# A change to a kernel

A Trainium2 kernel in raw Bass. Each change is traced through the code before it is run; then its result is given, and at the end why.

## The inputs

From the reference program:

~~~python
kernel_name = 'mk_adj_preln_d2_adj_r2_6a01e2'
_drawn_inputs = setup_inputs
def setup_inputs(seed: int=0):
    np.random.seed(seed)
    _w = jnp.asarray
    def _rec_inputs():
        import jax
        import jax.numpy as jnp
        _gk = jax.random.key(seed)
        x = -0.0005207 + 1.001 * jax.random.normal(jax.random.fold_in(_gk, 1), (8192, 128), jnp.float32)
        _a = jax.random.bernoulli(jax.random.fold_in(_gk, 2), 0.000488281, (8192, 8192))
        _a = jnp.logical_or(_a, jnp.swapaxes(_a, -1, -2))
        _a = jnp.logical_or(_a, jnp.eye(8192, dtype=bool))
        adj = _a.astype(jnp.int32)
        return (x, adj)
    x, adj = _rec_inputs()
    def _L0_gnn_setup():
        import jax, jax.numpy as jnp
        import numpy as np
        ALPHA = 0.2
        NEG_INF = -9000000000000000.0
        key = jax.random.key(seed)
        k1, k2, k3, k4 = jax.random.split(key, 4)
        N, F_in, F_out = (4096, 128, 128)
        x = jax.random.normal(k1, (N, F_in), dtype=jnp.float32)
        adj = jax.random.randint(k2, (N, N), 0, 2, dtype=jnp.int32)
        W = jax.random.normal(k3, (F_in, F_out), dtype=jnp.float32) * (1.0 / np.sqrt(F_in))
        a = jax.random.normal(k4, (2 * F_out, 1), dtype=jnp.float32) * 0.05
        return {'x': x, 'adj': adj, 'W': W, 'a': a}
    _L0_gnn_all = _L0_gnn_setup()
    _L0_gnn_in = {k: v for k, v in _L0_gnn_all.items() if k in ('W', 'a')}
    del _L0_gnn_all
    def _L1_gnn_setup():
        import math
        import jax, jax.numpy as jnp
        import numpy as np
        N = 4096
        F_IN = 128
        F_OUT = 128
        key = jax.random.key(seed)
        ks = jax.random.split(key, 9)
        s = 1.0 / math.sqrt(F_IN)
        return {'x': jax.random.normal(ks[0], (N, F_IN), dtype=jnp.float32), 'adj': jax.random.randint(ks[1], (N, N), 0, 2, dtype=jnp.int32), 'Wq': jax.random.uniform(ks[2], (F_OUT, F_IN), jnp.float32, -s, s), 'bq': jax.random.uniform(ks[3], (F_OUT,), jnp.float32, -s, s), 'Wk': jax.random.uniform(ks[4], (F_OUT, F_IN), jnp.float32, -s, s), 'bk': jax.random.uniform(ks[5], (F_OUT,), jnp.float32, -s, s), 'Wv': jax.random.uniform(ks[6], (F_OUT, F_IN), jnp.float32, -s, s), 'bv': jax.random.uniform(ks[7], (F_OUT,), jnp.float32, -s, s)}
    _L1_gnn_all = _L1_gnn_setup()
    _L1_gnn_in = {k: v for k, v in _L1_gnn_all.items() if k in ('Wq', 'bq', 'Wk', 'bk', 'Wv', 'bv')}
    del _L1_gnn_all
    return {'x': x, 'adj': adj, 'L0_gnn_W': _L0_gnn_in['W'], 'L0_gnn_a': _L0_gnn_in['a'], 'L1_gnn_Wq': _L1_gnn_in['Wq'], 'L1_gnn_bq': _L1_gnn_in['bq'], 'L1_gnn_Wk': _L1_gnn_in['Wk'], 'L1_gnn_bk': _L1_gnn_in['bk'], 'L1_gnn_Wv': _L1_gnn_in['Wv'], 'L1_gnn_bv': _L1_gnn_in['bv']}
def setup_inputs(seed=0):
    import zlib
    import numpy as np
    out = dict(_drawn_inputs(seed))
    spreads = {}
    factors = {'L1_gnn_Wq': 4.857, 'L1_gnn_bq': 8.0, 'L1_gnn_Wk': 4.468, 'L1_gnn_bk': 8.0}
    for name, (base, spread) in spreads.items():
        noise = np.random.default_rng([zlib.crc32(name.encode()), seed]).standard_normal(out[name].shape)
        drawn = base * np.exp(spread * noise) if base else spread * noise
        out[name] = jnp.asarray(drawn.astype(out[name].dtype))
    for name, factor in factors.items():
        out[name] = (out[name] * factor).astype(out[name].dtype)
    return out
~~~

## The kernel

This version passes the check below. Parts that the changes do not touch are left out, as marked.

~~~python
from contextlib import ExitStack
import concourse.bass as bass
from concourse import mybir
P = 128
F32 = mybir.dt.float32
F16 = mybir.dt.float16
BF16 = mybir.dt.bfloat16
I32 = mybir.dt.int32
U32 = mybir.dt.uint32
U16 = mybir.dt.uint16
ALU = mybir.AluOpType
ACT = mybir.ActivationFunctionType
AX = mybir.AxisListType
NEG = -9000000000000000.0
ALPHA = 0.2
EPS = 1e-05
SEGS = 16
PLACE = 64
PARTS = 8
WORDS = 8 * PARTS
DEPTH = 3
ROUND = 1.5 * 2 ** 29
SLOTS = 24
REGULAR = 6
OVER = SLOTS - REGULAR
OWN = 1 + REGULAR
CHUNKS = 3
ROWS = OWN + CHUNKS
QCOLS = CHUNKS * 128
GROUP = 4
QUARTERS = 4
WIDTH = 132
LISTED = 129
DEALT = 155
def two_layer_graph_attention(nc, x, adj, W, a, Wq, bq, Wk, bk, Wv, bv, out):
    N, D = x.shape
    assert D == P and N == SEGS * 512
    T = N // P
    G = T // GROUP
    SCALE = float(D) ** -0.5
    DE = D + 1
    QUARTER = N // QUARTERS
    x_tiles = x.rearrange("(t p) d -> p t d", p=P)
    out_tiles = out.rearrange("(t p) d -> p t d", p=P)
    col = lambda v: v.rearrange("(p o) -> p o", o=1)
    table0 = nc.dram_tensor("table0", [N + 1, WIDTH], F32, kind="Internal").ap()
    table1 = nc.dram_tensor("table1", [N + 1, D], F32, kind="Internal").ap()
    with ExitStack() as ctx:
        ARENA = 53000
        arena = ctx.enter_context(nc.sbuf_tensor("arena", [P, ARENA], F32))
        psum = ctx.enter_context(nc.psum_tensor("psum", [P, 8, 512], F32))
        sem = lambda name: ctx.enter_context(nc.semaphore(name))
        top = [0]
        def place(shape, dt=F32):
            count = 1
            for n in shape:
                count *= n
            words = -(-count * (2 if dt in (BF16, F16, U16) else 4) // 4)
            words += words % 2
            v = arena[:, top[0]:top[0] + words]
            top[0] += words
            assert top[0] <= ARENA, top
            if dt != F32:
                v = v.bitcast(dt)
            v = v[:, 0:count]
            names = "abcd"[:len(shape)]
            if len(shape) > 1:
                v = v.rearrange(f"p ({' '.join(names)}) -> p {' '.join(names)}",
                                **{k: n for k, n in zip(names, shape)})
            return v
        X = place([T, D])
        ident = place([P])
        ones = place([DE])
        bvrow = place([D])
        mix = place([2, DE])
        mix_bias = place([2, DE])
        mix_col = place([2])
        proj = place([2, D])
# ... lines 79 to 90 left out
        pre_all = place([T])
        idx_all = place([T, ROWS - 1], U32)
        slot_all = place([T, CHUNKS])
        pad_all = place([T, 1 + SLOTS], BF16)
# ... lines 95 to 100 left out
        pad = place([GROUP, 1 + SLOTS])
        idx_now = place([GROUP, ROWS - 1], U32)
        owned_list = place([GROUP, CHUNKS, DEALT])
        owned = owned_list[:, :, :, 0:P]
        early = top[0]
        Gt = place([GROUP, ROWS, WIDTH])
        weighted = place([CHUNKS, P])
        acc_sb = place([2, WIDTH])
        l10 = place([2, ROWS])
        slot_e = place([2, CHUNKS, OVER])
        S = place([2, 1 + SLOTS])
        neg_max = place([2, 1])
        gap = place([2, CHUNKS])
        p10 = place([2, ROWS])
        rinv = place([2, 1])
        pos = place([2, D])
# ... lines 117 to 121 left out
        w_sb, wq_sb, wk_sb, wv_sb = (weights[:, n, :] for n in range(4))
        wk_bk = place([DE])
        cols = place([4])
        a1_c, a2_c, bq_c, bk_c = (cols[:, n:n + 1] for n in range(4))
# ... lines 126 to 136 left out
        wh_rows = place([4, 2, WIDTH])
        assert top[0] <= early + (GROUP * ROWS - 1) * WIDTH
        zeros = Gt[0:1, GROUP - 1, ROWS - 1, :]
        top[0] = layers
        ident16 = place([P], BF16)
# ... lines 142 to 147 left out
        part_c = place([WORDS])
        off_diag = place([2, P], BF16)
        words = place([2, 2, WORDS])
        moved = place([2 * WORDS])
        rounded = place([2 * WORDS])
        node_base = place([2 * WORDS])
        bits = place([2, 2 * WORDS])
        tops = place([DEPTH, 2 * WORDS])
        second = place([DEPTH - 1, 2, WORDS])
        cand = place([2, 72])
        cand2 = place([2, 72])
        is_listed = place([2, SLOTS])
        over16 = place([2], BF16)
        dealt = place([GROUP, DEALT])
        e10 = place([ROWS])
        s1_10 = place([GROUP, ROWS])
        picked = place([CHUNKS, OVER])
        node_q = place([CHUNKS])
        ww = place([D + 2])
        stage = place([GROUP, D])
        sums, counts, is_over, is_bare = (tops.rearrange("p n w -> p (n w)")[:, T * n:T * (n + 1)] for n in range(4))
        stats = place([GROUP, 6])
        m_gap = place([GROUP])
        m_sum = place([GROUP])
        m_var = place([GROUP])
        m_root = place([GROUP])
        m_sq = place([GROUP])
        m_rstd = place([GROUP])
        m_shift = place([GROUP])
        top[0] = layers
        h_col = place([2, P])
        u_row = place([GROUP, DE + P])
        prod = place([ROWS, DE])
        slots = place([OWN, DE])
        scaled_bias = place([DE])
        accn = place([2, D])
        accT = place([2, P])
        top[0] = common
        stats_w = place([T, 6])
        gap_w = place([T])
        mean_w = place([T])
        var_w = place([T])
        sd_w = place([T])
        rstd_w = place([T])
        shift_w = place([T])
        wH = place([T, D])
        wHT = place([N])
        wadj = place([QUARTERS, QUARTER], I32)
        wS = place([N])
        penalty = place([QUARTER])
        wPT = place([2, 512])
        wstage = place([GROUP, D])
        wrows = place([P])
        wUT = place([P])
        wcbias = place([1])
        wpmax = place([QUARTERS])
        wnmax = place([1])
        wrsum = place([1])
        wrrec = place([1])
        wAT = place([P])
        wz = place([D])
        wzneg = place([D])
        wzexp = place([D])
        wzpos = place([D])
        bank = lambda n: psum[:, n, :]
        V = [bank(0), bank(1)]
        deal_ps = [bank(2 + k)[:, 0:CHUNKS * DEALT].rearrange("p (c k) -> p c k", c=CHUNKS) for k in range(2)]
# ... lines 215 to 219 left out
        own_ps = [bank(k)[:, 0:CHUNKS * P].rearrange("p (c q) -> p c q", c=CHUNKS) for k in range(2)]
        uq_ps = [bank(2 + k)[:, 0:CHUNKS * DE].rearrange("p (c d) -> p c d", c=CHUNKS) for k in range(2)]
        h_col_ps = bank(7)[:, 0:P]
        u_ps = bank(7)[:, 128:128 + DE]
        accT_ps = [bank(4 + k)[:, 256:256 + P] for k in range(2)]
        o_ps = [bank(4 + k)[:, 384:384 + D] for k in range(2)]
# ... lines 226 to 271 left out
        rows_in = [sem(f"rows_in{k}") for k in range(GROUP)]
# ... lines 273 to 284 left out
        chained = sem("chained")
# ... lines 286 to 347 left out
        WCH = 512
        WCHUNKS = N // WCH
        PER_QUARTER = max(QUARTER // WCH, 1)
        WTILES = WCH // P
# ... lines 352 to 354 left out
        PICK, LATE, DONE = 3, 6, 7
        PAIRS = T // 2
        UNITS = T // 2
        def live(t, lag):
            return not isinstance(t, int) or 0 <= t - lag < T
        def at_least(eng, what, n):
            if not isinstance(n, int) or n > 0:
                eng.wait_ge(what, n)
        def unrolled(body, end):
            for g in range(end):
                body(g)
        def bodies(eng, body, lo, hi, end):
            for g in range(lo):
                body(g)
            with eng.Fori(lo, hi) as g:
                body(g)
            for g in range(hi, end):
                body(g)
        def counted(eng, n, body):
            body(0, True)
            with eng.Fori(1, n) as i:
                body(i, False)
        def groups(eng, body):
            body(0, True, G == 1)
            with eng.Fori(1, G - 1) as g:
                body(g, False, False)
            body(G - 1, False, True)
        one = lambda v: v.rearrange("p (o k) -> p o k", o=1)
        @block.sync
        def _(sp):
            for k in range(4):
                sp.dma_start(X[:, 16 * k:16 * k + 16, :], x_tiles[:, 16 * k:16 * k + 16, :]).then_inc(x_in[k], 16)
            def load_adj(tile, k, q):
                sp.dma_start(adj_sb[:, k, q, :], adj[bass.ds(tile * P, P), q * QUARTER:(q + 1) * QUARTER])\
                  .then_inc(adj_in[k][q], 16)
# ... lines 390 to 397 left out
            def load_self(v, k):
                sp.dma_start(Gt[:, k, 0, :], table0[bass.ds(v * P + 1, P), :]).then_inc(self_in[k], 16)
            def load_group(g):
                for b in range(GROUP):
# ... lines 402 to 427 left out
                    def load_whole(t, first):
                        for q in range(QUARTERS):
                            if layer or not first:
                                sp.wait_ge(w_adj_used[q], t + layer * T)
                            elif q == 0:
                                sp.wait_ge(w_x_again, 16)
                            sp.dma_start(wadj[:, q, :], adj[bass.ds(t * P, P), q * QUARTER:(q + 1) * QUARTER])\
                              .then_inc(w_adj_in[q], 16)
# ... lines 436 to 439 left out
            with sp.Else():
                sp.wait_ge(table1_in, 16 * G)
                def write_out(g):
                    sp.wait_ge(x_done, T + (g + 1) * GROUP)
                    sp.dma_start(out_tiles[:, bass.ds(g * GROUP, GROUP), :], X[:, bass.ds(g * GROUP, GROUP), :])\
                      .then_inc(out_written, 16)
                def own_rows(g):
                    for b in range(GROUP):
                        t = g * GROUP + b
                        sp.wait_ge(summed, T + t - 3)
                        sp.dma_start(Gt[:, b, 0, 0:D], table1[bass.ds(t * P + 1, P), :]).then_inc(self_in[b], 16)
                    if not isinstance(g, int) or g >= 2:
                        write_out(g - 2)
# ... lines 453 to 457 left out
        def _(pool):
            small = dict(channel_multiplier=0, allow_small_or_imprecise_dtypes=True)
            scratch_u, scratch_p, scratch_q = hT[:, 0, 0:P], h_rows.rearrange("p a b d -> p (a b d)"), mine[:, 0, :]
            nc.gpsimd.memset(ones[:, :], 1.0).then_inc(pool_consts, 1)
            pool.wait_ge(pool_consts, 1)
            nc.gpsimd.affine_select(out=ident[:, :], in_=ones[:, 0:P], compare_op=ALU.is_equal, fill=0.0, base=0,
                                    pattern=[[-1, P]], channel_multiplier=1).then_inc(pool_consts, 1)
            nc.gpsimd.affine_select(out=scratch_u, in_=ones[:, 0:P], compare_op=ALU.is_ge, fill=0.0, base=0,
                                    pattern=[[1, P]], channel_multiplier=-1).then_inc(pool_consts, 1)
            nc.gpsimd.memset(eps[:, :], EPS).then_inc(pool_consts, 1)
            nc.gpsimd.memset(ones16[:, :], 1.0).then_inc(pool_consts, 1)
            nc.gpsimd.memset(mix[:, 0, :], 0.0).then_inc(pool_consts, 1)
            nc.gpsimd.memset(mix_bias[:, 0, :], 0.0).then_inc(pool_consts, 1)
            nc.gpsimd.memset(obias[:, 0, :], 0.0).then_inc(pool_consts, 1)
            nc.gpsimd.memset(wh_rows[:, :, :, :], 1.0).then_inc(pool_consts, 1)
            nc.gpsimd.memset(Gt[:, GROUP - 1, ROWS - 1, :], 0.0).then_inc(pool_consts, 1)
            nc.gpsimd.iota(iota_over[:, :], pattern=[[1, OVER]], base=0, **small).then_inc(pool_consts, 1)
            nc.gpsimd.iota(part_c[:, :], pattern=[[PLACE, PARTS], [0, 8]], base=0, **small).then_inc(pool_consts, 1)
            nc.gpsimd.iota(scratch_p, pattern=[[0, PARTS], [1, PLACE]], base=0, **small).then_inc(pool_consts, 1)
            nc.gpsimd.iota(scratch_q, pattern=[[1, QCOLS]], base=0, **small).then_inc(pool_consts, 1)
            nc.gpsimd.iota(iota_q[:, :], pattern=[[P, CHUNKS]], base=0, channel_multiplier=1,
                           allow_small_or_imprecise_dtypes=True).then_inc(pool_consts, 1)
            pool.wait_ge(pool_consts, 15)
            pool.dma_start(table0[0:1, :], zeros).then_inc(zeros_in, 16)
            pool.dma_start(table1[0:1, :], zeros[:, 0:D]).then_inc(zeros_in, 16)
            for i in range(UNITS):
                pool.wait_ge(wh_kept, i + 1)
                pool.dma_start(table0[1 + 2 * P * i:1 + 2 * P * (i + 1), :].rearrange("(t p) d -> p t d", p=P),
                               wh_rows[:, i % 4, :, :]).then_inc(table0_in[i % 4], 16)
            for k in range(4):
                pool.wait_ge(table0_in[k], 16 * UNITS // 4)
            pool.wait_ge(zeros_in, 32)
            for v in range(T):
                if v >= GROUP:
                    pool.wait_ge(summed, v - 3)
                pool.wait_ge(idx_done, v + 1)
                for c in range(ROWS - 1):
                    pool.indirect_dma_start(Gt[:, v % GROUP, c + 1, :], None, table0,
                                            bass.IndirectOffsetOnAxis(idx_now[:, v % GROUP, c:c + 1], 0))\
                        .then_inc(rows_in[v % GROUP], 16)
            pool.wait_ge(flag_done, 1)
            whole = pool.value_load(flag[0:1, 0:1], min_val=0, max_val=1)
            with pool.If(whole > 0):
                for layer in range(2):
                    with pool.Fori(0, WCHUNKS) as i:
                        pool.wait_ge(w_h_done, (i + 1) * WTILES + layer * T)
                        nc.gpsimd.tensor_copy(wH[:, bass.ds(i * WTILES, WTILES), :], wstage[:, :, :]).then_inc(w_h_kept, 1)
                    pool.wait_ge(w_ht_done, (layer + 1) * WCHUNKS)
                    def copy_rows(i, first):
                        if layer or not first:
                            pool.wait_ge(w_u_done, i + layer * T)
                        nc.gpsimd.tensor_copy(wrows[:, :], wHT[:, bass.ds(i * P, P)]).then_inc(w_rows_done, 1)
                    counted(pool, T, copy_rows)
            with pool.Else():
                pool.wait_ge(summed, T)
                nc.gpsimd.memset(Gt[:, :, :, D:DE], 1.0).then_inc(ones_in_rows, 1)
                pool.wait_ge(ones_in_rows, 1)
                pool.wait_ge(table1_in, 16 * G)
                for t in range(T):
                    pool.wait_ge(summed, T + t - 3)
                    pool.wait_ge(idx_done, T + t + 1)
                    for c in range(ROWS - 1):
                        pool.indirect_dma_start(Gt[:, t % GROUP, c + 1, 0:D], None, table1,
                                                bass.IndirectOffsetOnAxis(idx_now[:, t % GROUP, c:c + 1], 0))\
                            .then_inc(rows_in[t % GROUP], 16)
        @block.vector
        def _(dve):
            dve.wait_ge(consts_in, 16 * 9)
            dve.wait_ge(pool_consts, 15)
            nc.vector.tensor_scalar(spread[:, 0, :], ones[:, 0:D], bq_c, None, ALU.mult).then_inc(spread_done, 1)
            nc.vector.tensor_scalar(spread[:, 1, :], ones[:, 0:D], a2_c, None, ALU.mult).then_inc(spread_done, 1)
            nc.vector.tensor_copy(wk_bk[:, 0:D], wk_sb).then_inc(spread_done, 1)
            nc.vector.tensor_copy(wk_bk[:, D:DE], bk_c).then_inc(spread_done, 1)
            nc.vector.tensor_copy(ident16[:, :], ident[:, :]).then_inc(dve_consts, 1)
            nc.vector.tensor_copy(upto[:, :], hT[:, 0, 0:P]).then_inc(dve_consts, 1)
# ... lines 533 to 542 left out
            DVE_CONSTS = 9 + SEGS
# ... lines 544 to 547 left out
            def hide_diag(tile, k):
                nc.vector.tensor_scalar(off_diag[:, k, :], ident16[:, :], neg_diag[:, bass.ds(tile, 1)], None, ALU.mult)\
                  .then_inc(off_done, 1)
# ... lines 551 to 554 left out
            dve.wait_ge(mixed, 1)
            nc.vector.tensor_copy(mix[:, 0, D:DE], bank(3)[:, 0:1]).then_inc(mixed_sb, 1)
            nc.vector.tensor_copy(mix_bias[:, 0, 0:D], bank(3)[:, 128:256]).then_inc(mixed_sb, 1)
            nc.vector.tensor_copy(mix[:, 1, :], bank(4)[:, 0:DE]).then_inc(mixed_sb, 1)
            nc.vector.tensor_copy(mix_bias[:, 1, :], bank(5)[:, 0:DE]).then_inc(mixed_sb, 1)
            nc.vector.tensor_copy(mix_col[:, 0:1], bank(3)[:, 1:2]).then_inc(mixed_sb, 1)
            nc.vector.tensor_copy(mix_col[:, 1:2], bank(3)[:, 2:3]).then_inc(mixed_sb, 1)
# ... lines 562 to 593 left out
            def keep_turned(i):
                dve.wait_ge(h_turned, i + 1)
                nc.vector.tensor_copy(hT[:, i % 2, :], bank(2 + i % 2)[:, 0:2 * P]).then_inc(hT_done, 1)
            def keep_rows(i):
                ps = bank(4 + i % 2)[:, 0:2 * (D + 2)].rearrange("p (n d) -> p n d", n=2)
                dve.wait_ge(wh_done, i + 1)
                nc.vector.tensor_copy(self_s1[:, 2 * i:2 * i + 2, 1], ps[:, :, D + 1]).then_inc(s1_kept, 1)
                at_least(dve, table0_in[i % 4], 16 * (i // 4))
                nc.vector.tensor_copy(wh_rows[:, i % 4, :, 0:D + 2], ps).then_inc(wh_kept, 1)
            def extract(t, b, n):
                if n == 0:
                    dve.wait_ge(packed, t + 1)
                ins = nc.vector.max(words[:, b // 2, b % 2, 8 * n:8 * n + 8], V[b % 2][:, PLACE * n:PLACE * (n + 1)])
                if n == PARTS - 1:
                    ins.then_inc(top_done, 1)
            DECODE = 11
            def decode(pair, k, tile):
                step = [0]
                def done(ins):
                    ins.then_inc(decoded, 1)
                    step[0] += 1
                def after(n):
                    dve.wait_ge(decoded, DECODE * pair + n)
# ... lines 617 to 662 left out
            def count(tile, r, pair):
                at = bass.ds(tile, 2)
                dve.wait_ge(list_top, SLOTS // 8 * (tile + 2))
                nc.vector.tensor_scalar(is_listed[:, :, :], dealt[:, r:r + 2, LISTED:LISTED + SLOTS], 0.0, None, ALU.is_gt)\
                  .then_inc(count_done, 1)
                dve.wait_ge(count_done, 3 * pair + 1)
                nc.vector.tensor_reduce(count_all[:, at], is_listed[:, :, :], AX.X, ALU.add).then_inc(count_done, 1)
                dve.wait_ge(count_done, 3 * pair + 2)
                nc.vector.tensor_scalar(over16[:, :], count_all[:, at], -float(REGULAR), 0.0, ALU.add, ALU.max)\
                  .then_inc(count_done, 1)
                nc.vector.tensor_copy(dealt[:, r:r + 2, P:DEALT:DEALT - 1 - P], self_s1[:, at, :]).then_inc(count_kept, 1)
            def split(tile, r, pair):
                at = bass.ds(tile, 2)
                dve.wait_ge(ends_done, pair + 1)
                nc.vector.tensor_tensor(dealt[:, r:r + 2, LISTED + SLOTS], ends_ps, over16[:, :], ALU.subtract).then_inc(split_done, 1)
                nc.vector.tensor_tensor(pre_all[:, at], ends_ps, over16[:, :], ALU.subtract).then_inc(split_done, 1)
                nc.vector.tensor_scalar(end_all[:, at], ends_ps, 1.0, None, ALU.mult).then_inc(split_done, 1)
            def mark(v, b, pair):
                dve.wait_ge(split_done, 3 * (pair + 1))
                nc.vector.tensor_scalar(from_end[:, :], iota16[:, :], end_all[:, bass.ds(v, 1)], None, ALU.is_ge)\
                  .then_inc(fe_done, 1)
                dve.wait_ge(fe_done, v + 1)
                nc.vector.scalar_tensor_tensor(out=mine[:, b, :], in0=iota16[:, :],
                                               scalar=dealt[:, b, LISTED + SLOTS:LISTED + SLOTS + 1], in1=from_end[:, :],
                                               op0=ALU.is_ge, op1=ALU.subtract).then_inc(mine_done, 1)
            PICK_STEPS = 10
            def pick(v, b):
# ... lines 690 to 692 left out
                def after(n):
                    dve.wait_ge(pick_done, PICK_STEPS * v + n)
                over = LISTED + REGULAR
                dve.wait_ge(owned_done, v + 1)
                nc.vector.tensor_tensor(slot_all[:, at, :], one(iota_q), one(ps[:, :, LISTED + SLOTS]), ALU.subtract)\
                  .then_inc(pick_done, 1)
                nc.vector.tensor_copy(s1_10[:, b, OWN:ROWS], ps[:, :, DEALT - 1]).then_inc(pick_done, 1)
                after(1)
                nc.vector.tensor_tensor(hot[:, b, :, :], one(iota_over).to_broadcast([P, CHUNKS, OVER]),
# ... lines 702 to 706 left out
                nc.vector.tensor_tensor(picked[:, :, :], hot[:, b, :, :], ps[:, :, over:LISTED + SLOTS], ALU.mult)\
                  .then_inc(pick_done, 1)
                nc.vector.tensor_scalar(s1_10[:, b, 0:OWN], ones[:, 0:OWN], dealt[:, b, DEALT - 1:DEALT], None, ALU.mult)\
                  .then_inc(pick_done, 1)
                after(5)
                nc.vector.tensor_reduce(node_q[:, :], picked[:, :, :], AX.X, ALU.add).then_inc(pick_done, 1)
                nc.vector.tensor_scalar(pad[:, b, :], dealt[:, b, P:LISTED + SLOTS], 0.0, NEG, ALU.is_le, ALU.mult)\
                  .then_inc(pick_done, 1)
# ... lines 715 to 720 left out
                nc.vector.tensor_copy(idx_all[:, at, :], idx_now[:, b:b + 1, :]).then_inc(pick_done, 1)
            cut_k = lambda w, k: w.rearrange("p (c o) -> p c o", o=1).to_broadcast([P, w.shape[1], k])
            def spread_scores(tt, k, r):
                dve.wait_ge(score_done, tt + 1)
                nc.vector.tensor_tensor(slot_e[:, k, :, :], hot[:, r, :, :], cut_k(l10[:, k, OWN:ROWS], OVER), ALU.mult)\
                  .then_inc(slot_e_done, 1)
            def score0(u, k, r, n):
                dve.wait_ge(rows_in[r], 16 * (ROWS - 1) * n)
                dve.wait_ge(self_in[r], 16 * n)
                nc.vector.tensor_tensor(e10[:, :], Gt[:, r, :, D], s1_10[:, r, :], ALU.add).then_inc(e_done, 1)
                dve.wait_ge(e_done, u + 1)
                nc.vector.scalar_tensor_tensor(out=l10[:, k, :], in0=e10[:, :], scalar=ALPHA, in1=e10[:, :],
                                               op0=ALU.mult, op1=ALU.max).then_inc(score_done, 1)
                spread_scores(u, k, r)
            def maxima(tt, k, r):
                nc.vector.tensor_tensor(S[:, k, 0:OWN], l10[:, k, 0:OWN], pad[:, r, 0:OWN], ALU.add).then_inc(s_done, 1)
                dve.wait_ge(scattered, tt + 1)
                nc.vector.tensor_tensor(S[:, k, OWN:], by_slot_ps[k], pad[:, r, OWN:], ALU.add).then_inc(s_done, 1)
                dve.wait_ge(s_done, 2 * tt + 2)
                nc.vector.tensor_reduce(neg_max[:, k, :], S[:, k, :], AX.X, ALU.max, negate=True).then_inc(max_done, 1)
            def below(tt, k):
                dve.wait_ge(max_spread, tt + 1)
                nc.vector.tensor_tensor(gap[:, k, :], l10[:, k, OWN:ROWS], max_ps[k], ALU.add).then_inc(gap_done, 1)
            def weigh(tt, k, r):
                dve.wait_ge(p_done, 2 * tt + 2)
                dve.wait_ge(owned_done, tt + 1)
                nc.vector.tensor_tensor(weighted[:, :, :], owned[:, r, :, :], cut_k(p10[:, k, OWN:ROWS], P), ALU.mult)\
                  .then_inc(weighted_done, 1)
            def add_slot(tt, k, r, c, width):
                if c:
                    dve.wait_ge(chained, OWN * tt + c)
                    nc.vector.scalar_tensor_tensor(out=acc_sb[:, k, 0:width], in0=Gt[:, r, c, 0:width], scalar=p10[:, k, c:c + 1],
                                                   in1=acc_sb[:, k, 0:width], op0=ALU.mult, op1=ALU.add).then_inc(chained, 1)
                else:
                    nc.vector.tensor_scalar(acc_sb[:, k, 0:width], Gt[:, r, 0, 0:width], p10[:, k, 0:1], None, ALU.mult)\
                      .then_inc(chained, 1)
            def add_slots(t, k, r):
                nc.vector.tensor_tensor(slots[:, :, :], Gt[:, r, 0:OWN, 0:DE], cut_k(p10[:, k, 0:OWN], DE), ALU.mult)\
                  .then_inc(chained, 1)
                dve.wait_ge(chained, OWN * T + 2 * t + 1)
                nc.vector.tensor_reduce(acc_sb[:, k, 0:DE], slots.rearrange("p c d -> p d c"), AX.X, ALU.add).then_inc(chained, 1)
            def total(tt, k, width):
                dve.wait_ge(acc_done, tt + 1)
                dve.wait_ge(chained, OWN * (tt + 1) if tt < T else OWN * T + 2 * (tt - T + 1))
                nc.vector.tensor_tensor(acc_sb[:, k, 0:width], acc_ps[k][:, 0:width], acc_sb[:, k, 0:width], ALU.add)\
                  .then_inc(summed, 1)
                dve.wait_ge(summed, tt + 1)
                nc.vector.reciprocal(rinv[:, k, :], acc_sb[:, k, width - 1:width]).then_inc(rinv_done, 1)
            def finish(w, tt, k):
                at = bass.ds(w, 1)
                at_least(dve, x_done, tt - 1)
                dve.wait_ge(post_done, tt + 1)
                nc.vector.scalar_tensor_tensor(out=y[:, k, :], in0=zexp[:, k, :], scalar=1.0, in1=pos[:, k, :],
                                               op0=ALU.min, op1=ALU.add).then_inc(y_done, 1)
                dve.wait_ge(y_done, tt + 1)
                nc.vector.scalar_tensor_tensor(out=X[:, at, :], in0=y[:, k:k + 1, :], scalar=-1.0, in1=X[:, at, :],
                                               op0=ALU.add, op1=ALU.add).then_inc(x_done, 1)
            def measure(w, b):
                dve.wait_ge(x_done, w + 1)
                nc.vector.bn_stats(stats[:, b, :], X[:, bass.ds(w, 1), :]).then_inc(stats_done, 1)
            def moments(g):
                def after(n):
                    dve.wait_ge(moment1, 9 * g + n)
                dve.wait_ge(stats_done, (g + 1) * GROUP)
                nc.vector.tensor_tensor(m_gap[:, :], stats[:, :, 1], stats[:, :, 4], ALU.subtract).then_inc(moment1, 1)
                nc.vector.tensor_tensor(m_sum[:, :], stats[:, :, 1], stats[:, :, 4], ALU.add).then_inc(moment1, 1)
                nc.vector.tensor_tensor(m_sq[:, :], stats[:, :, 2], stats[:, :, 5], ALU.add).then_inc(moment1, 1)
                after(1)
                nc.vector.scalar_tensor_tensor(out=m_gap[:, :], in0=m_gap[:, :], scalar=0.25, in1=m_gap[:, :],
                                               op0=ALU.mult, op1=ALU.mult).then_inc(moment1, 1)
                after(4)
                nc.vector.scalar_tensor_tensor(out=m_var[:, :], in0=m_sq[:, :], scalar=1.0 / D, in1=m_gap[:, :],
                                               op0=ALU.mult, op1=ALU.add).then_inc(moment1, 1)
            def polish(g):
                def after(n):
                    dve.wait_ge(moment1, 9 * g + n)
                dve.wait_ge(root_done, 2 * g + 2)
# ... lines 798 to 809 left out
            def survey(g):
                for b in range(GROUP):
                    t = g * GROUP + b
                    u, v, w = t - LATE, t - PICK, t - DONE
                    if b % 2 and live(t, 3):
                        split(t - 3, (t - 3) % GROUP, (t - 3) // 2)
                    if live(t, -1):
# ... lines 817 to 824 left out
                    for n in range(PARTS):
                        if n < OWN and live(t, DONE):
                            add_slot(w, w % 2, w % GROUP, n, D + 3)
                        if live(t, 0):
                            extract(t, b, n)
# ... lines 830 to 863 left out
            def judge():
                dve.wait_ge(mask_done, QUARTERS * T)
                dve.wait_ge(split_done, 3 * PAIRS)
                nc.vector.tensor_reduce(sums[:, :], sum_all[:, :, :], AX.X, ALU.add).then_inc(bad_done, 1)
                nc.vector.tensor_tensor(counts[:, :], count_all[:, :], self_s1[:, :, 0], ALU.add).then_inc(bad_done, 1)
                nc.vector.tensor_scalar(is_over[:, :], end_all[:, :], float(QCOLS), None, ALU.is_gt).then_inc(bad_done, 1)
# ... lines 870 to 872 left out
                dve.wait_ge(bad_done, 5)
                nc.vector.tensor_reduce(bad[:, 0:1], sums[:, :], AX.X, ALU.max).then_inc(bad_done, 1)
                nc.vector.tensor_reduce(bad[:, 1:2], is_over[:, :], AX.X, ALU.max).then_inc(bad_done, 1)
                nc.vector.tensor_reduce(bad[:, 2:3], is_bare[:, :], AX.X, ALU.max).then_inc(bad_done, 1)
                dve.wait_ge(bad_done, 8)
                nc.vector.tensor_reduce(bad_row[:, :], bad[:, :], AX.X, ALU.max).then_inc(bad_done, 1)
            unrolled(survey, 19)
            dve.wait_ge(flag_done, 1)
            whole = dve.value_load(flag[0:1, 0:1], min_val=0, max_val=1)
            with dve.If(whole > 0):
                def moments(nth):
                    with dve.Fori(0, T) as i:
                        dve.sem_inc(in_step, 1)
                        nc.vector.bn_stats(stats_w[:, bass.ds(i, 1), :], X[:, bass.ds(i, 1), :]).then_inc(w_stats_done, 1)
                    dve.wait_ge(w_stats_done, nth * T)
                    nc.vector.tensor_tensor(gap_w[:, :], stats_w[:, :, 1], stats_w[:, :, 4], ALU.subtract).then_inc(w_gap_done, 1)
                    nc.vector.tensor_tensor(mean_w[:, :], stats_w[:, :, 1], stats_w[:, :, 4], ALU.add).then_inc(w_mean_done, 1)
                    nc.vector.tensor_tensor(var_w[:, :], stats_w[:, :, 2], stats_w[:, :, 5], ALU.add).then_inc(w_var_done, 1)
                    dve.wait_ge(w_gap_done, 2 * nth - 1)
                    nc.vector.scalar_tensor_tensor(out=gap_w[:, :], in0=gap_w[:, :], scalar=0.25, in1=gap_w[:, :],
                                                   op0=ALU.mult, op1=ALU.mult).then_inc(w_gap_done, 1)
                    dve.wait_ge(w_gap_done, 2 * nth)
                    dve.wait_ge(w_var_done, 2 * nth - 1)
                    nc.vector.scalar_tensor_tensor(out=var_w[:, :], in0=var_w[:, :], scalar=1.0 / D, in1=gap_w[:, :],
                                                   op0=ALU.mult, op1=ALU.add).then_inc(w_var_done, 1)
                    dve.wait_ge(w_sd_done, nth)
                    nc.vector.reciprocal(rstd_w[:, :], sd_w[:, :]).then_inc(w_rstd_done, 1)
                    dve.wait_ge(w_rstd_done, nth)
                    dve.wait_ge(w_mean_done, nth)
                    nc.vector.scalar_tensor_tensor(out=shift_w[:, :], in0=mean_w[:, :], scalar=-0.5, in1=rstd_w[:, :],
                                                   op0=ALU.mult, op1=ALU.mult).then_inc(w_shift_done, 1)
                for layer in range(2):
# ... lines 905 to 913 left out
                    with dve.Fori(0, T) as i:
                        t = i + base
                        dve.wait_ge(w_u_done, t + 1)
                        nc.vector.tensor_scalar(wcbias[:, :], bank(7)[:, 0:1], mix_bias[:, layer, D:DE],
                                                1.0 if layer == 0 else SCALE, ALU.add, ALU.mult).then_inc(w_cbias_done, 1)
                        for q in range(QUARTERS):
                            piece = wS[:, q * QUARTER:(q + 1) * QUARTER]
# ... lines 921 to 936 left out
                        dve.wait_ge(w_masked, QUARTERS * t + QUARTERS)
                        nc.vector.tensor_reduce(wnmax[:, :], wpmax[:, :], AX.X, ALU.max).then_inc(w_pmax_done, 1)
                        dve.wait_ge(w_pmax_done, t + 1)
                        nc.vector.tensor_scalar(wnmax[:, :], wnmax[:, :], -1.0, None, ALU.mult).then_inc(w_nmax_done, 1)
# ... lines 941 to 957 left out
            with dve.Else():
                def publish(t, b):
                    nc.vector.tensor_copy(idx_now[:, b:b + 1, :], idx_all[:, bass.ds(t, 1), :]).then_inc(idx_done, 1)
                def prepare(t, b):
                    at = bass.ds(t, 1)
                    dve.wait_ge(mine_done, T + t)
                    nc.vector.tensor_scalar(from_end[:, :], iota16[:, :], end_all[:, at], None, ALU.is_ge).then_inc(fe_done, 1)
                    nc.vector.tensor_scalar(pad[:, b:b + 1, :], pad_all[:, at, :], 1.0, None, ALU.mult).then_inc(hot_done, 1)
                    nc.vector.tensor_tensor(hot[:, b, :, :], one(iota_over).to_broadcast([P, CHUNKS, OVER]),
                                            slot_all[:, at, :].rearrange("p o (c k) -> p (o c) k", k=1)
                                            .to_broadcast([P, CHUNKS, OVER]), ALU.is_equal).then_inc(hot_done, 1)
                    dve.wait_ge(fe_done, T + t + 1)
                    nc.vector.scalar_tensor_tensor(out=mine[:, b, :], in0=iota16[:, :], scalar=pre_all[:, at],
                                                   in1=from_end[:, :], op0=ALU.is_ge, op1=ALU.subtract).then_inc(mine_done, 1)
                def keep_u(t, b):
                    dve.wait_ge(u_done, t + 1)
                    nc.vector.scalar_tensor_tensor(out=u_row[:, b, P:], in0=u_ps, scalar=SCALE, in1=scaled_bias[:, :],
                                                   op0=ALU.mult, op1=ALU.add).then_inc(u_kept, 1)
                def score1(u, b, k, n):
                    dve.wait_ge(rows_in[b], 16 * (ROWS - 1) * n)
                    dve.wait_ge(self_in[b], 16 * n)
                    nc.vector.tensor_tensor(prod[:, 0:OWN, :], Gt[:, b, 0:OWN, 0:DE],
                                            u_row[:, b:b + 1, P:].to_broadcast([P, OWN, DE]), ALU.mult).then_inc(e_done, 1)
                    dve.wait_ge(own_done, u + 1)
                    nc.vector.tensor_tensor(prod[:, OWN:ROWS, :], Gt[:, b, OWN:ROWS, 0:DE], uq_ps[k], ALU.mult)\
                      .then_inc(e_done, 1)
                    dve.wait_ge(e_done, T + 2 * u + 2)
                    nc.vector.tensor_reduce(l10[:, k, :], prod[:, :, :], AX.X, ALU.add).then_inc(score_done, 1)
                    spread_scores(T + u, k, b)
                def attend(g):
                    for b in range(GROUP):
                        t = g * GROUP + b
                        r, k = (b - 2) % GROUP, b % 2
                        back, m = (b - 3) % GROUP, (b - 3) % 2
                        if live(t, -1):
                            publish(t + 1, (b + 1) % GROUP)
                        if live(t, 3):
                            weigh(T + t - 3, m, back)
                        if live(t, 1):
                            keep_u(t - 1, (b - 1) % GROUP)
                        if live(t, 2):
                            score1(t - 2, r, k, G + g + (b - 2) // GROUP + 1)
                        if live(t, 3):
                            add_slots(t - 3, m, back)
                        if live(t, 2):
                            maxima(T + t - 2, k, r)
                        if live(t, 3):
                            total(T + t - 3, m, DE)
                        if live(t, 0):
                            prepare(t, b)
                        if live(t, 2):
                            below(T + t - 2, k)
                        if live(t, 4):
                            finish(t - 4, T + t - 4, k)
                nc.vector.tensor_scalar(scaled_bias[:, :], mix_bias[:, 1, :], SCALE, None, ALU.mult).then_inc(dve_consts, 1)
                dve.wait_ge(dve_consts, DVE_CONSTS + 3)
                publish(0, 0)
                unrolled(attend, G + 1)
        @block.scalar
        def _(act):
            flat = adj.rearrange("n m -> (n m)")
            act.dma_start(diag[:, :], flat[0:N * N:N + 1].rearrange("(t p) -> p t", p=P),
                          allow_slow_non_contiguous=True).then_inc(diag_in, 16)
            act.preload_act_table_set("natural_log_exp_and_others")
            act.wait_ge(pool_consts, 15)
            def read_quarter(tile, k, q, nth):
                act.wait_ge(adj_in[k][q], 16 * nth)
                nc.scalar.activation(mask[:, k, q * QUARTER:(q + 1) * QUARTER], adj_sb[:, k, q, :], ACT.Relu,
                                     accum_out=sum_all[:, bass.ds(tile, 1), q:q + 1].rearrange("p o c -> p (o c)"))\
                  .then_inc(mask_done, 1)
            def start_rows(i):
                at_least(act, h_turned, i - 1)
                for n in range(2):
                    m = 2 * i + n
                    nc.scalar.activation(h_rows[:, i % 2, n, :], X[:, m, :], ACT.Relu, bias=shift[:, m:m + 1],
                                         scale=rstd[:, m:m + 1]).then_inc(h_done, 1)
            for q in range(QUARTERS):
# ... lines 1035 to 1041 left out
            def post(tt, k, src):
                act.wait_ge(rinv_done, tt + 1)
                nc.scalar.activation(pos[:, k, :], src, ACT.Relu, scale=rinv[:, k, :])
                nc.scalar.activation(zexp[:, k, :], src, ACT.Exp, scale=rinv[:, k, :]).then_inc(post_done, 1)
            def prob_rows(tt, k):
                act.wait_ge(max_done, tt + 1)
                nc.scalar.activation(p10[:, k, 0:OWN], S[:, k, 0:OWN], ACT.Exp, bias=neg_max[:, k, :]).then_inc(p_done, 1)
            def prob_over(tt, k):
                act.wait_ge(gap_done, tt + 1)
                nc.scalar.activation(p10[:, k, OWN:ROWS], gap[:, k, :], ACT.Exp).then_inc(p_done, 1)
            def survey(g):
                for b in range(GROUP):
                    t = g * GROUP + b
                    u, v, w = t - LATE, t - PICK, t - DONE
                    def quarter(q):
                        m = t + 2 if q == 0 else t + 1
                        if m < T:
                            if q == 0:
                                act.wait_ge(packed, m - 1)
                            read_quarter(m, m % 2, q, m // 2 + 1)
# ... lines 1062 to 1092 left out
            with act.If(whole > 0):
                def rows_h(m, to, signal):
                    nc.scalar.activation(to, X[:, bass.ds(m, 1), :], ACT.Relu, bias=shift_w[:, bass.ds(m, 1)],
                                         scale=rstd_w[:, bass.ds(m, 1)]).then_inc(signal, 1)
                for layer in range(2):
                    base = layer * T
                    def freed(i, layer=layer):
                        act.wait_ge(w_h_kept, i + layer * WCHUNKS)
                        act.wait_ge(w_h_turned, i + layer * WCHUNKS)
                    act.wait_ge(w_var_done, 2 * layer + 2)
                    nc.scalar.activation(sd_w[:, :], var_w[:, :], ACT.Sqrt, bias=eps[:, 0:1]).then_inc(w_sd_done, 1)
                    act.wait_ge(w_shift_done, layer + 1)
                    def stage_group(g, first, last):
                        if layer or not first:
                            freed(g)
                        for b in range(GROUP):
                            rows_h(g * GROUP + b, wstage[:, b:b + 1, :], w_h_done)
                    groups(act, stage_group)
                    with act.Fori(0, T) as i:
# ... lines 1112 to 1116 left out
                        for c in range(WCHUNKS):
                            act.wait_ge(w_s_done, WCHUNKS * t + c + 1)
                            nc.scalar.activation(wS[:, c * WCH:(c + 1) * WCH], wpsS[c % 2], ACT.Identity,
                                                 bias=wcbias[:, 0:1], scale=1.0 if layer == 0 else SCALE).then_inc(w_s_moved, 1)
                        act.wait_ge(w_nmax_done, t + 1)
                        nc.scalar.activation(wS[:, :], wS[:, :], ACT.Exp, bias=wnmax[:, 0:1], accum_out=wrsum[:, 0:1])\
# ... lines 1123 to 1159 left out
        def _(pe):
# ... lines 1161 to 1171 left out
            nc.tensor.matmul(bank(4)[:, 0:DE], wq_sb, wk_bk[:, :], start=True, stop=True)
            nc.tensor.matmul(bank(5)[:, 0:DE], spread[:, 0, :], wk_bk[:, :], start=True, stop=True).then_inc(mixed, 1)
            pe.wait_ge(dve_consts, 9 + SEGS)
            def pack(tile, k, segments):
                for s in segments:
                    if s % 4 == 0:
                        pe.wait_ge(mask_done, QUARTERS * tile + s // 4 + 1)
                    nc.tensor.matmul(V[k], shifted[:, s, :], mask[:, k, s * 512:(s + 1) * 512], start=(s == 0), stop=False)
            def pack_end(tile, k, n, seg):
                pe.wait_ge(off_done, tile + 1)
                hide = shifted[:, seg, :] if isinstance(seg, int) else \
                    shifted[:, bass.ds(seg, 1), :].rearrange("p o d -> p (o d)")
                nc.tensor.matmul(V[k][:, n * P:(n + 1) * P], hide, off_diag[:, k, :], start=False, stop=False)
                nc.tensor.matmul(V[k], ones16[0:1, :], place16[0:1, :], start=False, stop=True).then_inc(packed, 1)
# ... lines 1186 to 1188 left out
            def turn_rows(i):
                at_least(pe, hT_done, i - 1)
                pe.wait_ge(h_done, 2 * i + 2)
                for n in range(2):
                    last = nc.tensor.transpose(bank(2 + i % 2)[:, n * P:(n + 1) * P],
                                               h_rows[:, i % 2, n, :], ident[:, :])
                last.then_inc(h_turned, 1)
            def project_rows(i):
                pe.wait_ge(hT_done, i + 1)
                at_least(pe, wh_kept, i - 1)
                for n in range(2):
                    last = nc.tensor.matmul(bank(4 + i % 2)[:, n * (D + 2):(n + 1) * (D + 2)], hT[:, i % 2, n * P:(n + 1) * P],
                                            ww[:, :], start=True, stop=True)
                last.then_inc(wh_done, 1)
            def scatter(tt, k, r):
                pe.wait_ge(slot_e_done, tt + 1)
                pe.wait_ge(owned_done, tt + 1)
                for c in range(CHUNKS):
                    last = nc.tensor.matmul(by_slot_ps[k], owned[:, r, c, :], slot_e[:, k, c, :], start=(c == 0),
                                            stop=(c == CHUNKS - 1))
                last.then_inc(scattered, 1)
            def spread_max(tt, k, r):
                pe.wait_ge(max_done, tt + 1)
                for c in range(CHUNKS):
                    last = nc.tensor.matmul(max_ps[k][:, c:c + 1], mine[:, r, c * P:(c + 1) * P], neg_max[:, k, :],
                                            start=True, stop=True)
                last.then_inc(max_spread, 1)
            def sum_up(tt, k, r, width):
                pe.wait_ge(weighted_done, tt + 1)
                for c in range(CHUNKS):
                    last = nc.tensor.matmul(acc_ps[k][:, 0:width], weighted[:, c, :], Gt[:, r, OWN + c, 0:width],
                                            start=(c == 0), stop=(c == CHUNKS - 1))
                last.then_inc(acc_done, 1)
            def survey(g):
                for b in range(GROUP):
# ... lines 1224 to 1227 left out
                    if live(t, PICK):
                        pe.wait_ge(mine_done, v + 1)
                        at_least(pe, owned_done, v - 1)
                        for c in range(CHUNKS):
                            last = nc.tensor.matmul(deal_ps[v % 2][:, c, :], mine[:, v % GROUP, c * P:(c + 1) * P],
                                                    dealt[:, v % GROUP, :], start=True, stop=True)
                        last.then_inc(deal_done, 1)
                    if live(t, DONE):
                        at_least(pe, summed, w - 1)
# ... lines 1237 to 1262 left out
            with pe.If(whole > 0):
                for layer in range(2):
                    base = layer * T
                    def turn_chunk(i, first):
                        pe.wait_ge(w_h_done, (i + 1) * WTILES + base)
                        if layer or not first:
                            pe.wait_ge(w_ht_done, i + layer * WCHUNKS)
                        for n in range(WTILES):
                            last = nc.tensor.transpose(wpsT[0][:, n * P:(n + 1) * P], wstage[:, n, :], ident[:, :])
                        last.then_inc(w_h_turned, 1)
                    counted(pe, WCHUNKS, turn_chunk)
                    pe.wait_ge(w_ht_done, (layer + 1) * WCHUNKS)
                    pe.wait_ge(w_h_kept, (layer + 1) * WCHUNKS)
                    with pe.Fori(0, T) as i:
# ... lines 1277 to 1288 left out
                        def weigh(c):
                            pe.wait_ge(w_pt_done, WCHUNKS * t + c + 1)
                            for n in range(WTILES):
                                last = nc.tensor.matmul(bank(4)[:, 0:P], wH[:, c * WTILES + n, :],
                                                        wPT[:, c % 2, n * P:(n + 1) * P], start=(c == 0 and n == 0),
                                                        stop=(c == WCHUNKS - 1 and n == WTILES - 1))
                            last.then_inc(w_pt_used, 1)
                        for c in range(WCHUNKS):
                            if c >= 2:
                                pe.wait_ge(w_pt_done, WCHUNKS * t + c - 1)
                            for n in range(WTILES):
                                at = c * WCH + n * P
                                last = nc.tensor.transpose(wpsT[c % 2][:, n * P:(n + 1) * P], wS[:, at:at + P], ident[:, :])
                            last.then_inc(w_p_turned, 1)
                            if c >= 1:
                                weigh(c - 1)
# ... lines 1305 to 1310 left out
            with pe.Else():
                def attend(g):
                    for b in range(GROUP):
# ... lines 1314 to 1321 left out
                        if live(t, 1):
# ... lines 1323 to 1325 left out
                            for c in range(CHUNKS):
                                mine_c = mine[:, j, c * P:(c + 1) * P]
                                nc.tensor.matmul(own_ps[m][:, c, :], mine_c, ident[:, :], start=True, stop=True)
                                last = nc.tensor.matmul(uq_ps[m][:, c, :], mine_c, u_row[:, j, P:], start=True, stop=True)
                            last.then_inc(own_done, 1)
                        if live(t, 0):
                            pe.wait_ge(self_in[b], 16 * (G + g + 1))
                            at_least(pe, u_kept, t)
                            nc.tensor.transpose(h_col_ps, Gt[:, b, 0, 0:D], ident[:, :]).then_inc(h_col_done, 1)
                        if live(t, 2):
                            scatter(T + t - 2, k, r)
# ... lines 1337 to 1346 left out
_INS = ['x', 'adj', 'L0_gnn_W', 'L0_gnn_a', 'L1_gnn_Wq', 'L1_gnn_bq', 'L1_gnn_Wk', 'L1_gnn_bk', 'L1_gnn_Wv', 'L1_gnn_bv']
_OUTS = [((8192, 128), 'float32')]
def kernel(**inputs):
# ... lines 1350 to 1355 left out
    for name in _INS:
        a = _np.ascontiguousarray(inputs[name])
        arrays[f"in_{name}_dram"] = a
        args.append(nc.dram_tensor(f"in_{name}_dram", a.shape, _mybir.dt.from_np(a.dtype), kind="ExternalInput").ap())
    for i, (shape, dtype) in enumerate(_OUTS):
        dt = _mybir.dt.from_np(_np.dtype(dtype))
        args.append(nc.dram_tensor(f"out_{i}_dram", shape, dt, kind="ExternalOutput").ap())
# ... lines 1363 to 1366 left out
~~~

## The check

Each version is built for the chip and then run in the instruction-level simulator with its race detector on. The run must end, and the outputs must be finite and agree with the reference within bounds. A version can fail by a data race, a semaphore race, a deadlock, NaN or inf, wrong values, a read of memory that it has not written, or a refusal by the build. The simulator fills memory that was never written with NaN and refuses most reads of bytes that still belong to an earlier tile.

## Change 1, to the kernel above

~~~diff
--- before.py
+++ after.py
@@ -29,6 +29,7 @@
 QCOLS = CHUNKS * 128
 GROUP = 4
 QUARTERS = 4
+BATCH = 3
 WIDTH = 132
 LISTED = 129
 DEALT = 155
@@ -492,6 +493,10 @@
                     pool.wait_ge(summed, v - 3)
                 pool.wait_ge(idx_done, v + 1)
                 for c in range(ROWS - 1):
+                    if c % BATCH == 0 and v * (ROWS - 1) + c >= 2 * BATCH:
+                        last = v * (ROWS - 1) + c - BATCH
+                        of, nth = divmod(last - 1, ROWS - 1)
+                        pool.wait_ge(rows_in[of % GROUP], 16 * ((ROWS - 1) * (of // GROUP) + nth + 1))
                     pool.indirect_dma_start(Gt[:, v % GROUP, c + 1, :], None, table0,
                                             bass.IndirectOffsetOnAxis(idx_now[:, v % GROUP, c:c + 1], 0))\
                         .then_inc(rows_in[v % GROUP], 16)
~~~

### Trace

1. The hunks in order.
 - Hunk 1 adds the Python constant `BATCH = 3`. It touches no memory.
 - Hunk 2 is inside Pool's layer-0 loop `for v in range(T)`. Before every third indirect gather, Pool waits on `rows_in[of % GROUP]`. No buffer, index, bank, shape or increment changes. The layer-1 gathers under `pool.Else()` are untouched.

2. Numbers. GROUP=4, REGULAR=6 and CHUNKS=3, so OWN=7, ROWS=10 and each tile has ROWS-1 = 9 gathers. T=64. Each gather ends with `.then_inc(rows_in[v % GROUP], 16)`, so a tile adds 144 to its slot's semaphore.

3. First trips.
 - v=0, c=0 and c=3: 0 and 3 are below 6, so there is no wait.
 - v=0, c=6: last=3, divmod(2, 9) gives of=0, nth=2, and the wait is `rows_in[0]` >= 48. Six gathers on that semaphore have been issued by then, worth up to 96.
 - v=1, c=0: last=6, divmod(5, 9) gives of=0, nth=5, and the wait is `rows_in[0]` >= 96 with nine gathers issued, up to 144.
 - v=1, c=3: last=9, divmod(8, 9) gives of=0, nth=8, and the wait is 144, the full total.
 - v=1, c=6: last=12, of=1, nth=2, and the wait is `rows_in[1]` >= 48.

4. Middle and last trips.
 - v=20, c=6: position 186, last=183, of=20, nth=2, and the wait is `rows_in[0]` >= 16*(9*5+3) = 768.
 - v=63, c=6: position 573, last=570, of=63, nth=2, and the wait is `rows_in[3]` >= 16*(9*15+3) = 2208. That semaphore can reach 16*(135+6) = 2256 by then.

5. Can a wait be unreachable? Each target counts gathers at positions 0..last-1, issued BATCH or more positions earlier on the same Pool stream. Those gathers depend only on waits already passed. At v=4, c=0: last=33, divmod(32, 9) gives of=3, nth=5, and the target on `rows_in[3]` is 96, from tile 3, already issued. Nothing later is needed, so there is no new cycle, and `pool.wait_ge(summed, v - 3)` is unchanged.

6. Does the wait put the data at risk? The bytes in `Gt[:, v % GROUP, c + 1, :]` are still guarded by `pool.wait_ge(summed, v - 3)` before reuse, and score0 still reads after `dve.wait_ge(rows_in[r], 16 * (ROWS - 1) * n)`. The new waits only delay issue. No stale read or wrong value arises, whichever gathers meet the count.

7. Which increments can meet each wait? At v=0, c=6 the value 48 is meant to be gathers c=0,1,2. Gathers c=3,4,5 are in flight on the same `rows_in[0]`, with no wait separating the two batches. The Trainium skill's DMA page states that a transfer finishes as up to 16 independent increments, that with two DMAs in flight on one semaphore the wait for an earlier one can be filled by the later one's increments, and that completion order does not follow the queue. So 48 can be reached with c=0 still moving, from any mix of the six.

8. Does another line close that? Between c=0 and c=5 of v=0 stand only `pool.wait_ge(idx_done, v + 1)`, before the loop, and no completion wait. The c=3 condition is false at v=0. For v>=1 the wait at c=3 covers the previous tile's semaphore only. Hence the c=6 wait is ambiguous in every tile, and the next tile's c=0 wait (96 with nine issued) likewise: the previous tile's last three gathers were issued after only its 48.

9. Was this already so before the change? The printed DVE wait uses 144*n. A slot's next nine gathers follow `summed`, which follows that wait through score and total, so only the full count of everything issued could meet it. Likewise keep_rows' wait on `table0_in[i % 4]` asks for all that has been issued there. The partial counts are new. Of the three waits per tile, only the c=3 one (144) is a full total.

10. Other places. The name `last` is local to the Pool function and unused in its printed lines. `of` and `nth` are plain integers, since the loop is Python. No space is added. The omitted parts of survey and pick carry the idx and score schedule and do not alter which Pool gathers share `rows_in`.

11. Weighing. Values, memory and progress hold. The one fault is a wait on a partial count while several unordered DMAs raise the same semaphore, first at v=0, c=6, on every schedule. With the race detector on, a semaphore race is the forecast. The remaining doubt is whether the detector treats gathers of one Pool queue as ordered.

Verdict before the run: it fails with a semaphore race (chance of passing: 10 in 100).

### Result

The version failed with a semaphore race.

~~~text
SemaphoreRace: Pool (I-821) waits for semaphore $159 rows_in0 >= 48, which can be met by Pool (I-803) (incremented it to 16), Pool (I-806) (incremented it to 32), Pool (I-809) (incremented it to 48) and also by Pool (I-812) (incremented it to 64), Pool (I-815) (incremented it to 80), Pool (I-818) (incremented it to 96): on hardware the wait may pass after either.
~~~

## Trying a fix

Steps 7 and 8 found it: `rows_in0 >= 48` at v=0, c=6 is meant for I-803, I-806 and I-809, while I-812, I-815 and I-818 (c=3 to 5) also raise it. Each pacing wait must ask for everything issued on its semaphore; the next c=0 wait (96 of 144) needs this too.

~~~diff
--- before.py
+++ after.py
@@ -494,6 +494,6 @@
                 pool.wait_ge(idx_done, v + 1)
                 for c in range(ROWS - 1):
-                    if c % BATCH == 0 and v * (ROWS - 1) + c >= 2 * BATCH:
-                        last = v * (ROWS - 1) + c - BATCH
+                    if c and c % BATCH == 0 and v * (ROWS - 1) + c >= 2 * BATCH:
+                        last = v * (ROWS - 1) + c - (BATCH if c == BATCH else 0)
                         of, nth = divmod(last - 1, ROWS - 1)
                         pool.wait_ge(rows_in[of % GROUP], 16 * ((ROWS - 1) * (of // GROUP) + nth + 1))
~~~

At c=6 the wait now counts all six gathers issued for the tile; at c=3 it still takes the previous tile's full nine. The c=0 wait goes, since the c=6 wait already covers it. Every later increment of the same semaphore follows its wait on Pool. At most six gathers stay in flight, counts stay reachable and no semaphore is added. The doubt is a fault elsewhere that the first message hid. Chance of passing: 93 in 100.

The patched version passed the check.

The run confirms that the named race is gone and that none hid behind it; the patched version was not run on a chip. The patch cures the fault but gives up overlap: at c=6 the second batch must land too. The cause's "must ask for everything issued" is too strong: uncounted increments ordered after the counted ones would also be safe. The layer-1 gathers have no pacing wait to mend.

## Why change 1 failed

On a DMA semaphore, an increment of a transfer in flight that a wait does not count is safe only when ordered after the wait or after the increments counted, and the second batch was neither; the Trainium skill's DMA page states that on trn2, when two DMAs in flight share one semaphore, increments of the later one can meet a wait meant for the earlier. Before the change, the printed waits on `rows_in` asked for the full count, and `summed` kept a slot's next gathers behind them. On a chip the wait could indeed pass early, but it only paces issue, so no data depends on it. Chip behaviour was not run.

The trace in hindsight. The forecast was right, by the true cause; step 7 decided it, naming the same wait, value and six gathers as the message.

Step 10's "unused in its printed lines" holds for the kernel as printed before the change: Pool's function has no `last` there, and only the added lines set and read it.

The other counts recompute: 96 and 144 at v=1, 768 at v=20, 2208 against 2256 at v=63. Step 6 rightly found the data still guarded.

The result settles the doubt in step 11: the detector does not treat the increments of gathers from one Pool queue as ordered. Step 10 set aside the omitted parts of survey and pick; the finding did not rest on them. The patched version kept a wait at c=3 for the full total, which agrees with step 9.

To carry over. When a change adds a wait on a DMA semaphore, compare its target with every increment of that semaphore that is not ordered after the wait: with those transfers still in flight, a smaller target is ambiguous unless the uncounted increments are ordered after the counted ones, for example by a completion wait between the transfers. This holds even where the wait guards no data.
